# A change to a kernel

A Trainium2 kernel in raw Bass. Each change is traced through the code before it is run; then its result is given, and at the end why.

## The inputs

From the reference program:

~~~python
kernel_name = 'mk_early_fusion_d1_tok_img1024_r4_550f61'
~~~

The reference program's inputs, by name, type and shape:

~~~text
x: float32 [16, 3, 256, 256]
txt: float32 [16, 128, 256]
L0_tok_scharr: float32 [2, 1, 3, 3]
L0_attn_qkv_w: float32 [768, 256]
L0_attn_qkv_b: float32 [768]
L0_attn_proj_w: float32 [256, 256]
L0_attn_proj_b: float32 [256]
L0_ffn_gate_w: float32 [8, 256]
L0_ffn_gate_b: float32 [8]
L0_ffn_w1: float32 [8, 256, 352]
L0_ffn_b1: float32 [8, 352]
L0_ffn_w3: float32 [8, 256, 352]
L0_ffn_b3: float32 [8, 352]
L0_ffn_w2: float32 [8, 352, 256]
L0_ffn_b2: float32 [8, 256]
L0_ffn_sw1: float32 [256, 352]
L0_ffn_sb1: float32 [352]
L0_ffn_sw3: float32 [256, 352]
L0_ffn_sb3: float32 [352]
L0_ffn_sw2: float32 [352, 256]
L0_ffn_sb2: float32 [256]
~~~

## The kernel

This version passes the check below. Parts that the changes do not touch are left out, as marked.

~~~python
from contextlib import ExitStack
import concourse.bass as bass
from concourse import mybir
F32 = mybir.dt.float32
F16 = mybir.dt.float16
U32 = mybir.dt.uint32
I32 = mybir.dt.int32
ALU = mybir.AluOpType
ACT = mybir.ActivationFunctionType
AX = mybir.AxisListType.X
P = 128
IMG = 256
C = 256
KC = C // P
HEADS, HD = 16, 16
QUADS, G = 4, 4
WINDOW = 64
SCALE = HD ** -0.5
# ... lines 19 to 30 left out
BLK = 8
ORDER = (2, 3, 1, 0)
# ... lines 33 to 37 left out
def need(eng, sem, value):
    if not (isinstance(value, int) and value <= 0):
        eng.wait_ge(sem, value)
def program(nc, x, txt, scharr, qkv_w, qkv_b, proj_w, proj_b, gate_w, gate_b, w1, b1, w3, b3, w2, b2,
            sw1, sb1, sw3, sb3, sw2, sb2, k_ident, k_sel, k_own_dx, k_mask_a, k_mask_t, k_aug_k, k_turn_c,
            k_parity, k_before, k_tri, k_ebase, k_tile, out):
# ... lines 44 to 47 left out
    N = T * P
# ... lines 49 to 56 left out
    with ExitStack() as ctx:
        def sb(name, shape, dt=F32):
            return ctx.enter_context(nc.sbuf_tensor(name, shape, dt))
        ps = ctx.enter_context(nc.psum_tensor("ps", [P, 8, 512], F32))
        before = sb("before", [P, E, E])
# ... lines 62 to 82 left out
        tile_cum = sb("tile_cum", [1, E])
        tile_red = sb("tile_red", [1, 4, NT])
        tile_tab = sb("tile_tab", [1, 2, NT], I32)
        w1_h = sb("w1_h", [P, EA, KC, HID], F16)
        w1_l = sb("w1_l", [P, EA, KC, HID], F16)
        w3_h = sb("w3_h", [P, EA, KC, HID], F16)
        w3_l = sb("w3_l", [P, EA, KC, HID], F16)
        w2_h = sb("w2_h", [P, EA, HC, C], F16)
        w2_l = sb("w2_l", [P, EA, HC, C], F16)
        with ExitStack() as pa:
            def sa(name, shape, dt=F32):
                return pa.enter_context(nc.sbuf_tensor(name, shape, dt))
            stage = sa("stage", [P, 2 * NW + HC * C])
            nat = stage[:, 0:8 * C].rearrange("p (j c) -> p j c", c=C)
# ... lines 97 to 103 stand in the diff
            taps = sa("taps", [P, 6])
            conv_h = sa("conv_h", [P, 2, 32], F16)
            conv_l = sa("conv_l", [P, 2, 32], F16)
            strip = sa("strip", [P, 2, BLK, IMG], F16)
            bq4 = sa("bq4", [P, 6])
            bv = sa("bv", [P, C])
            pb = sa("pb", [P, C])
            gb = sa("gb", [P, E])
            qkvT_h = sa("qkvT_h", [P, KC, 3 * C], F16)
            qkvT_l = sa("qkvT_l", [P, KC, 3 * C], F16)
            projT_h = sa("projT_h", [P, KC, C], F16)
            projT_l = sa("projT_l", [P, KC, C], F16)
            gateT_h = sa("gateT_h", [P, KC, E], F16)
            gateT_l = sa("gateT_l", [P, KC, E], F16)
# ... lines 118 to 131 left out
            q_n = sa("q_n", [P, 2, N], F16)
            q_h = sa("q_h", [P, 2, 2, N], F16)
            q_l = sa("q_l", [P, 2, N], F16)
            k_h = sa("k_h", [P, 2, N], F16)
            k_l = sa("k_l", [P, 2, N], F16)
            v_pad = sa("v_pad", [P, T, HEADS, 2 * HD])
# ... lines 138 to 142 left out
            mx = sa("mx", [P, 2, T, P], F16)
            k_a = sa("k_a", [P, QUADS, N], F16)
            aug_r = sa("aug_r", [P, N], F16)
            prob = sa("prob", [P, 2, G, N])
            flat = prob[:, :, :, :].rearrange("p a g n -> p (a g n)")
# ... lines 148 to 184 left out
            xe_h = se("xe_h", [P, 2, KC, TW], F16)
            xe_l = se("xe_l", [P, 2, KC, TW], F16)
            yo = se("yo", [P, 2, 2, C])
            x2c = se("x2c", [P, 2, 2, KC, N], F16)
            h1c = se("h1c", [P, 2, T, C])
            yg = se("yg", [P, 2, T, 2, C])
            idxc = se("idxc", [P, 2, T, 2], U32)
            acc = se("acc", [P, 2, T, C])
            u3 = se("u3", [P, 2, N])
            prd = se("prd", [P, 2, N])
            hs = se("hs", [P, 2, N])
            hT_h = se("hT_h", [P, 2, HC, N], F16)
            hT_l = se("hT_l", [P, 2, HC, N], F16)
        s = {n: ctx.enter_context(nc.semaphore(n)) for n in (
# ... lines 199 to 205 stand in the diff
            "total", "padidx", "padsc", "tab", "tabc",
            "xg0", "xg1", "xT3", "xeh", "xel", "up", "u3", "prod", "silu", "hl", "yps", "yo", "st0", "st1",
            "cx0", "cx1", "ch0", "ch1", "idxc", "g0", "g1", "cup", "cu3", "cprod", "csilu", "chl", "cyps", "gated", "bgated",
            "cacc", "cfirst", "cdone", "co0", "co1")}
        N_CONST, N_CONST2 = 5, 8
        def mm3(out_ap, lh, ll, rh, rl, start, stop):
            nc.tensor.matmul(out_ap, lh, rh, start=start, stop=False)
            nc.tensor.matmul(out_ap, lh, rl, start=False, stop=False)
            return nc.tensor.matmul(out_ap, ll, rh, start=False, stop=stop)
        def row(v):
            return v.rearrange("(a n) -> a n", a=1)
        def rows_of(c):
            return P if c < HC - 1 else HLAST
        def bank_tiles(k):
            return ps[:, FB + k, :].rearrange("p (t d) -> p t d", t=2) if k == 0 else ps[:, FB + 1:FB + 2, 0:C]
        def own_half(v):
            return bass.AP(tensor=v.tensor, offset=v.offset, ap=[v.ap[0], v.ap[1], [4 * HD, HEADS // 2], [3 * HD, 2], [1, HD]])
# ... lines 223 to 230 left out
        def groups(eng, count, body, per=2, value=None):
            def group(j, end):
                seen = {}
                def read(at):
                    if at not in seen:
                        seen[at] = value(j + at)
                    return seen[at]
# ... lines 238 to 246 left out
        def _(sp):
# ... lines 248 to 259 left out
            def strips(n):
                sp.wait_ge(s["gray_st"], 64 + 32 * n + 32)
                for a in range(2):
                    for dx in range(3):
                        line = gray_d[a, 0:DXR, dx:dx + IMG]
                        src = bass.AP(tensor=line.tensor, offset=line.offset, ap=[line.ap[0], [32 * (IMG + 2), BLK], [1, IMG]])
                        sp.dma_start(strip[DXR * dx:DXR * (dx + 1), a], src).then_inc(s["strip"], 16)
            load_x(0)
            sp.dma_start(filt[:, :, :].rearrange("p j n -> p (j n)"), scharr.rearrange("a b c d -> b (a c d)").to_broadcast([P, 18])).then_inc(s["consts_f"], 16)
            for dst, src in ((sel, k_sel), (own_dx, k_own_dx)):
                sp.dma_start(dst[:], src).then_inc(s["consts_f"], 16)
# ... lines 271 to 274 left out
            sp.dma_start(nat[:, 0:6, :], qkv_w.rearrange("(j p) c -> p j c", p=P)).then_inc(s["nat_in"], 16)
            sp.dma_start(ident[:], k_ident).then_inc(s["nat_in"], 16)
            sp.dma_start(nat[:, 6:8, :], proj_w.rearrange("(j p) c -> p j c", p=P)).then_inc(s["nat_in"], 16)
            sp.dma_start(gate_n[:, :], gate_w).then_inc(s["nat_in"], 16)
            sp.dma_start(rows_qb[:, :], qkv_b.rearrange("(j p) -> j p", p=P)).then_inc(s["nat_in"], 16)
            sp.wait_ge(s["pads"], 2)
            for dst, be, bs in ((rows_b1, b1, sb1), (rows_b3, b3, sb3)):
                f = dst[:, :, :].rearrange("e c p -> e (c p)")
                sp.dma_start(f[0:E, 0:HID], be).then_inc(s["rb_in"], 16)
                sp.dma_start(f[E:EA, 0:HID], row(bs)).then_inc(s["rb_in"], 16)
            gray_out(0)
            load_x(1)
            load_txt(0)
# ... lines 288 to 294 stand in the diff
            for dst, src in ((before, k_before), (tri, k_tri), (ebase, k_ebase), (tile_no, k_tile)):
                sp.dma_start(dst[:], src).then_inc(s["consts2"], 16)
            sp.wait_ge(s["strip"], 96)
            gray_out(1)
            sp.wait_ge(s["conv"], 2)
            strips(1)
            def store(n):
                need(sp, s["h1s"], n + 1)
                sp.dma_start(h1_d[n], h1[:, :, :]).then_inc(s["h1_out"], 16)
                need(sp, s["x2l"], n + 1)
                sp.dma_start(x2_d[n], x2[:, :, :, :]).then_inc(s["x2_out"], 16)
            def swap(n, ch):
                sp.wait_ge(s["sum"], 4 * n + 2 * ch + 2)
                need(sp, s["lnd"], 2 * n + ch)
                need(sp, s["aof"], 2 * n + ch)
                for g in range(G):
                    lo, hi = slice(32 * g, 32 * g + HD), slice(32 * g + HD, 32 * g + 2 * HD)
# ... lines 312 to 322 stand in the diff
                    gray_out(i + 2)
# ... lines 324 to 331 stand in the diff
            def rows(dram, r):
                return dram[bass.ds(r, TW), :].rearrange("(t p) d -> p t d", p=P)
            sp.wait_ge(s["total"], 1)
            sp.wait_ge(s["scat"], 96 * B)
            sp.wait_ge(s["x2_out"], 16 * B)
            sp.wait_ge(s["h1_out"], 16 * B)
            sp.wait_ge(s["padidx"], 1)
            for e in range(E):
                behind = sp.value_load(pad_row[0:1, e:e + 1], min_val=0, max_val=E * REGION - TW)
                sp.dma_start(rows(xs_d, behind), zrow[:, :].rearrange("p (a c) -> p a c", a=1).to_broadcast([P, 2, C])).then_inc(s["padsc"], 16)
            sp.wait_ge(s["padsc"], 16 * E)
            sp.wait_ge(s["tab"], 1)
            def load_tile(j, par, used):
# ... lines 345 to 375 left out
        def _(pe):
# ... lines 377 to 403 left out
            def turn_rows(src, sem):
                for k in range(KC):
                    for t in range(T):
                        last = nc.tensor.transpose(ps[:, FB + k, t * P:(t + 1) * P], src[:, t, k * P:(k + 1) * P], ident[:, :])
                last.then_inc(sem, 1)
            def qk(n, c):
                for k in range(KC):
                    w = slice(c * P, (c + 1) * P)
                    last = mm3(ps[:, FB + (c < 2), 0:N], qkvT_h[:, k, w], qkvT_l[:, k, w], xT_h[:, k, :], xT_l[:, k, :],
                               k == 0, k == KC - 1)
                last.then_inc(s["qk"], 1)
            def by_rows(lh, ll, rh, rl, sem, tiles=range(T)):
                for t in tiles:
                    for k in range(KC):
                        r = slice(t * P, (t + 1) * P)
                        last = mm3(ps[:, FB + t // 2, (t % 2) * C:(t % 2 + 1) * C], lh[:, k, r], ll[:, k, r],
                                   rh[:, k], rl[:, k], k == 0, k == KC - 1)
                if t == T - 1:
                    last.then_inc(sem, 1)
# ... lines 423 to 429 stand in the diff
                                     start=False, stop=False, skip_group_check=True)
                for t in range(T):
                    for f in range(2):
                        n0 = t * P + HALF * f
                        lo = max(0, n0 - WINDOW)
                        for g in ORDER:
                            r = slice(32 * g, 32 * g + 32)
                            last = nc.tensor.matmul(ps[HALF * f:HALF * (f + 1), g, (t + 1) * P - (n0 + HALF - lo):(t + 1) * P], q_h[r, pr, c, n0:n0 + HALF],
                                                    k_h[r, c, lo:n0 + HALF], start=False, stop=True, skip_group_check=True)
                last.then_inc(s["smax"], 1)
            def masks(heads):
                for g in heads:
                    nc.tensor.matmul(ps[:, g, 0:N], ident_h[:, :], mask_t[:, :].rearrange("p (a w) -> p a w", a=1).to_broadcast([P, T, P]),
                                     start=True, stop=False, skip_group_check=True)
            def masks_and_turn(n, q):
                pe.wait_ge(s["mx"], 8 * n + 2 * q + 1)
                masks((2, 3))
                pe.wait_ge(s["mx"], 8 * n + 2 * q + 2)
                masks((0, 1))
                for t in range(T):
                    last = nc.tensor.matmul(ps[:, t, N:512], mx[:, q % 2, t, :], ident_h[:, :], start=False, stop=True, skip_group_check=True)
                last.then_inc(s["mxT"], 1)
# ... lines 452 to 458 stand in the diff
                            m0 = j * P + HALF * f
                            w = min(P, N - m0)
                            km, qn = slice(m0, m0 + HALF), slice(m0, m0 + w)
                            for g in ORDER:
                                r = slice(32 * g, 32 * g + 32)
                                kk, qq = ((k_h[r, c, km], q_h[r, pr, c, qn]), (k_l[r, c, km], q_h[r, pr, c, qn]), (k_a[r, q, km], aug_r[r, qn]))[step]
                                last = nc.tensor.matmul(ps[HALF * f:HALF * (f + 1), g, j * P:j * P + w], kk, qq, start=False, stop=step == 2,
                                                        skip_group_check=True)
# ... lines 467 to 473 stand in the diff
                        w = min(P, N - m0)
                        for g in range(G):
                            last = nc.tensor.matmul(ps[32 * g:32 * g + 32, 4 + f, m0:m0 + w], v_pad[HALF * f:HALF * (f + 1), j, head_of(q, g), :],
                                                    prob[HALF * f:HALF * (f + 1), q % 2, g, j * P:j * P + w], start=True, stop=True,
                                                    skip_group_check=True)
                last.then_inc(s["av"], 1)
            def gate(n):
                for t in range(T):
                    for k in range(KC):
                        r = slice(t * P, (t + 1) * P)
                        last = mm3(ps[:, FB + 1, C + t * E:C + (t + 1) * E], x2[:, 0, k, r], x2[:, 1, k, r], gateT_h[:, k, :], gateT_l[:, k, :],
                                   k == 0, k == KC - 1)
                last.then_inc(s["lg"], 1)
# ... lines 487 to 498 left out
                turn_rows(xn1, s["xT"])
            def value(tiles):
                by_rows(xT_h, xT_l, qkvT_h[:, :, 2 * C:], qkvT_l[:, :, 2 * C:], s["vps"], tiles)
            def tail_logits(n):
                pe.wait_ge(s["x2l"], n + 1)
                gate(n)
            conv(0, 0)
            conv(0, 1)
            pe.wait_ge(s["edge"], 2)
            front_x(0)
            pe.wait_ge(s["xTl"], 1)
            qk(0, 2)
            qk(0, 0)
            pe.wait_ge(s["k_lo"], 1)
# ... lines 513 to 519 stand in the diff
                smax(i, 0)
                if back1:
                    attend(i - 1, 3)
                pe.wait_ge(s["k_lo"], 2 * i + 2)
                pe.wait_ge(s["q_lo"], 2 * i + 2)
                value(range(2))
                masks_and_turn(i, 0)
                value(range(2, T))
                scores(i, 0)
                pe.wait_ge(s["vaug"], 2 * i + 2)
                if back2:
                    position(i - 2)
                if not last:
                    conv(i + 1, 0)
                smax(i, 1)
                attend(i, 0)
                if back2:
                    pe.wait_ge(s["pp"], i - 1)
                if not last:
                    conv(i + 1, 1)
                masks_and_turn(i, 1)
                scores(i, 1)
                if not last:
                    pe.wait_ge(s["edge"], 2 * i + 4)
# ... lines 544 to 550 stand in the diff
                    pe.wait_ge(s["h1"], 2 * i)
                if not last:
                    front_x(i + 1)
                masks_and_turn(i, 2)
                scores(i, 2)
                if not last:
                    pe.wait_ge(s["xTl"], i + 2)
                    qk(i + 1, 2)
                    qk(i + 1, 0)
                smax(i, 3)
                attend(i, 2)
                if not last:
                    pe.wait_ge(s["k_lo"], 2 * i + 3)
                    pe.wait_ge(s["q_lo"], 2 * i + 3)
                if back1:
                    pe.wait_ge(s["xn2"], i)
                    turn_rows(xn2[:, 1 - par], s["xT2"])
                masks_and_turn(i, 3)
                scores(i, 3)
                if back1:
                    tail_logits(i - 1)
                if not last:
                    qk(i + 1, 3)
                if back1:
# ... lines 575 to 581 stand in the diff
            pe.wait_ge(s["pp"], B - 1)
            pe.wait_ge(s["aol"], 2 * B)
            by_rows(aoT_h, aoT_l, projT_h, projT_l, s["pj"])
            pe.wait_ge(s["h1"], 2 * B)
            pe.wait_ge(s["xn2"], B)
            turn_rows(xn2[:, (B - 1) % 2], s["xT2"])
            tail_logits(B - 1)
            pe.wait_ge(s["lgs"], B)
            position(B - 1)
            pe.wait_ge(s["pp"], B)
            nc.tensor.matmul(ps[:, 0, 0:E], tri[:, 1, :], counts[:, :], start=True, stop=True).then_inc(s["total"], 1)
            pe.wait_ge(s["tab"], 1)
            pe.wait_ge(s["w_lo"], 4 * EA)
            def turn_tile(n, par, nth):
# ... lines 596 to 611 left out
            def down(n, par, t, e, names):
                for c in range(HC):
                    m = rows_of(c)
                    r = slice(t * P, (t + 1) * P)
# ... lines 616 to 663 left out
        def _(act):
# ... lines 665 to 674 left out
            for j in range(8):
                for k in range(KC):
                    at = j * KC + k
                    dst = qkvT_h[:, k, j * P:(j + 1) * P] if j < 6 else projT_h[:, k, (j - 6) * P:(j - 5) * P]
                    nc.scalar.mul(dst, ps[:, at // 4, P * (at % 4):P * (at % 4 + 1)], SCALE if j < 2 else 1.0)
# ... lines 680 to 685 left out
            def root(n, k):
# ... lines 687 to 691 left out
                nc.scalar.activation(rstd[:, k, :], lnv[:, k, :], ACT.Exp, scale=-0.5).then_inc(s["rst" + tag], 1)
            def norm_rows(n, k, src, dst, done):
                act.wait_ge(s["nmr" + str(k + 1)], n + 1)
                for t in range(T):
                    last = nc.scalar.activation(dst[:, t, :], src[:, t, :], ACT.Identity, scale=nwt[:, k, t:t + 1], bias=nmr[:, k, t:t + 1])
                last.then_inc(done, 1)
            def norm1_rows(n):
                need(act, s["xT"], n)
                norm_rows(n, 0, h, xn1, s["xn1"])
            def norm2_rows(n, par):
                need(act, s["scat"], 96 * n - 96)
                norm_rows(n, 1, h1, xn2[:, par], s["xn2"])
            def xt_high(n):
                act.wait_ge(s["xT"], n + 1)
                need(act, s["vps"], n)
# ... lines 707 to 731 stand in the diff
                nc.scalar.copy(sums[:, q % 2, :], ps[:, 4, 0:N]).then_inc(s["low"], 1)
            def row_sums(n, ch):
                act.wait_ge(s["swap"], 256 * (2 * n + ch + 1))
                need(act, s["aof"], 2 * n + ch)
                nc.scalar.activation(rd[:, :], den[:, :], ACT.Ln).then_inc(s["lnd"], 1)
                act.wait_ge(s["lnd"], 2 * n + ch + 1)
                nc.scalar.activation(rd[:, :], rd[:, :], ACT.Exp, scale=-1.0).then_inc(s["rd"], 1)
            def ao_high(n, ch):
                act.wait_ge(s["aof"], 2 * n + ch + 1)
                need(act, s["pj"], n)
                nc.scalar.copy(aoT_h[:, ch, :], aof[:, :]).then_inc(s["aoh"], 1)
            def x2_high(n):
                act.wait_ge(s["xT2"], n + 1)
                need(act, s["x2_out"], 16 * n)
                nc.scalar.copy(x2[:, 0], ps[:, FB:FB + 2, 0:N]).then_inc(s["x2h"], 1)
            def gate_exp(n):
                act.wait_ge(s["lgs"], n + 1)
                nc.scalar.activation(rex[:, :, :], lgs[:, :, :], ACT.Exp).then_inc(s["rexp"], 1)
            gray_high(1)
            root(0, 0)
            norm1_rows(0)
            xt_high(0)
# ... lines 754 to 766 stand in the diff
                low_part(i, 0)
                if back1:
                    row_sums(i - 1, 1)
                if back1:
                    ao_high(i - 1, 1)
                softmax_exp(i, 1)
                if not last:
                    root(i + 1, 0)
                if after_next(i):
                    gray_high(i + 2)
                if not last:
                    norm1_rows(i + 1)
                low_part(i, 1)
                if not last:
                    xt_high(i + 1)
                softmax_exp(i, 2)
                if back1:
                    root(i - 1, 1)
                if not last:
                    k_out(i + 1, 0)
                if back1:
# ... lines 788 to 797 stand in the diff
                softmax_exp(i, 3)
                ao_high(i, 0)
                if back1:
                    gate_exp(i - 1)
            images(act, body)
            low_part(B - 1, 3)
            row_sums(B - 1, 1)
            ao_high(B - 1, 1)
            root(B - 1, 1)
            norm2_rows(B - 1, 1)
            x2_high(B - 1)
            gate_exp(B - 1)
            act.wait_ge(s["tab"], 1)
            def up_bias(n, par, c, e, width, nm):
# ... lines 812 to 856 left out
        def _(dve):
# ... lines 858 to 866 left out
            nc.vector.scalar_tensor_tensor(gray, gray, GRAY_R, xin[:, :, 1], ALU.mult, ALU.add).then_inc(s["gsum0"], 1)
            dve.wait_ge(s["gsum0"], 1)
            nc.vector.scalar_tensor_tensor(gray, xin[:, :, 2], GRAY_B, gray, ALU.mult, ALU.add).then_inc(s["gray"], 1)
# ... lines 870 to 876 left out
            link(nc.vector.tensor_reduce(taps[:, :], tap_f[:, :, :], AX, ALU.add))
            link(nc.vector.tensor_scalar(taps[:, :], taps[:, :], 0.5 * GRAY_W[1], None, ALU.mult))
            for q in range(2):
                link(nc.vector.tensor_scalar(conv_f[:, q, :], sel[:, 0, :], taps[:, 3 * q:3 * q + 1], None, ALU.mult))
                for dy in (1, 2):
                    link(nc.vector.scalar_tensor_tensor(conv_f[:, q, :], sel[:, dy, :], taps[:, 3 * q + dy:3 * q + dy + 1], conv_f[:, q, :], ALU.mult, ALU.add))
# ... lines 883 to 887 left out
            for j in range(8):
                for k in range(KC):
                    at = j * KC + k
                    w = slice(j * P, (j + 1) * P) if j < 6 else slice((j - 6) * P, (j - 5) * P)
                    lo, hi = (qkvT_l, qkvT_h) if j < 6 else (projT_l, projT_h)
                    ins = nc.vector.scalar_tensor_tensor(lo[:, k, w], ps[:, at // 4, P * (at % 4):P * (at % 4 + 1)], SCALE if j < 2 else 1.0,
# ... lines 894 to 897 left out
            def edge_sum(n, f):
# ... lines 899 to 901 left out
                nc.vector.tensor_reduce(h[:, f, :], ps[:, FB + f, :].rearrange("p (q w) -> p w q", q=2), AX, ALU.add, apply_absolute_value=True
                                        ).then_inc(s["edge"], 1)
            def norm_stats(n, k, src):
                tag = str(k + 1)
                need(dve, s["var" + tag], n)
                for t in range(T):
                    ins = nc.vector.bn_stats(stats[:, k, t, :], src[:, t, :])
# ... lines 909 to 914 left out
            def norm_scale(n, k):
# ... lines 916 to 920 left out
                nc.vector.scalar_tensor_tensor(nwt[:, k, :], mv[:, k, :, 1], eps[:, 0:1], nwt[:, k, :], ALU.add, ALU.mult).then_inc(s["nwt" + tag], 1)
                dve.wait_ge(s["nwt" + tag], 3 * n + 2)
                nc.vector.tensor_scalar(nwt[:, k, :], nwt[:, k, :], -0.5, 1.5, ALU.mult, ALU.add).then_inc(s["nwt" + tag], 1)
# ... lines 924 to 934 left out
            def v_out(n):
                dve.wait_ge(s["vps"], n + 1)
                need(dve, s["av"], 4 * n)
                for k, (t0, t1) in enumerate(((0, 2), (2, T))):
                    nc.vector.tensor_tensor(own_half(v_pad[:, t0:t1]), bank_tiles(k).rearrange("p t (a r d) -> p t a r d", a=HEADS // 2, r=2),
                                            bv[:, :].rearrange("p (b a r d) -> p b a r d", b=1, a=HEADS // 2, r=2).to_broadcast(
                                                [P, t1 - t0, HEADS // 2, 2, HD]),
                                            ALU.add).then_inc(s["vaug"], 1)
            def q_low(n, c):
                dve.wait_ge(s["q_ev"], 2 * n + c + 1)
                nc.vector.scalar_tensor_tensor(q_l[:, c, :], ps[:, FB + 1, 0:N], bq4[:, c:c + 1], q_n[:, c, :],
                                               ALU.add, ALU.subtract).then_inc(s["q_lo"], 1)
            def k_low(n, c):
                dve.wait_ge(s["k_hi"], 2 * n + c + 1)
                need(dve, s["st"], 4 * n + 2 * c - 2)
                nc.vector.scalar_tensor_tensor(k_l[:, c, :], ps[:, FB, 0:N], bq4[:, 2 + c:3 + c], k_h[:, c, :],
                                               ALU.add, ALU.subtract).then_inc(s["k_lo"], 1)
            def row_max(n, q):
                need(dve, s["mxT"], 4 * n + q - 1)
                pr = q % 2
                col = HD * (1 - pr)
                dve.wait_ge(s["smax"], 4 * n + q + 1)
                for g in (2, 0):
                    nc.vector.tensor_reduce(mx[:, pr].rearrange("p t (g r) -> p g t r", g=G)[:, g:g + 2, :, col],
                                            ps[:, g:g + 2, 0:N].rearrange("p g (t w) -> p g t w", t=T), AX, ALU.max).then_inc(s["mx"], 1)
            def augment(n, q):
                dve.wait_ge(s["mxT"], 4 * n + q + 1)
                dve.wait_ge(s["q_lo"], 2 * n + q // 2 + 1)
                need(dve, s["st"], 4 * n + q)
                nc.vector.scalar_tensor_tensor(aug_r[:, :].rearrange("p (t w) -> p t w", t=T), q_l[:, q // 2, :].rearrange("p (t w) -> p t w", t=T),
                                               parity[:, q % 2:q % 2 + 1], ps[:, 0:T, N:512], ALU.mult, ALU.subtract).then_inc(s["aug"], 1)
            def total(n, q):
                dve.wait_ge(s["low"], 4 * n + q + 1)
                nc.vector.tensor_tensor(sums[:, q % 2, HALF:N], ps[:, 5, HALF:N], sums[:, q % 2, HALF:N], ALU.add).then_inc(s["sum"], 1)
# ... lines 969 to 972 left out
            def residual(n, par):
# ... lines 974 to 976 left out
                for k, (t0, t1) in enumerate(((0, 2), (2, T))):
                    nc.vector.tensor_tensor(h1[:, t0:t1, :], bank_tiles(k), hp[:, par, t0:t1, :], ALU.add).then_inc(s["h1"], 1)
# ... lines 979 to 1000 left out
            def route_scores(n):
                then = routing(n, 1)
                dve.wait_ge(s["rexp"], n + 1)
                then(nc.vector.tensor_reduce(rsum[:, :], rex[:, :, :], AX, ALU.add))
                then(nc.vector.reciprocal(rinv[:, :], rsum[:, :]))
                then(nc.vector.tensor_tensor(score[:, :, :], rex[:, :, :], per_tile(rinv[:, :], E), ALU.mult))
                then(nc.vector.tensor_tensor(biased[:, :, :], score[:, :, :], gb[:, :].rearrange("p (a e) -> p a e", a=1).to_broadcast([P, T, E]), ALU.add))
                for t in range(T):
                    bi = biased[:, t, :]
                    other = bi.rearrange("p (a e) -> p a e", a=1).to_broadcast([P, E, E])
                    own = bi.rearrange("p (e a) -> p e a", a=1).to_broadcast([P, E, E])
                    nc.vector.tensor_tensor(cmp1[:, t], other, own, ALU.is_gt)
                    ins = nc.vector.tensor_tensor(cmp2[:, t], other, own, ALU.is_equal)
                then(ins)
            def route_choice(n):
# ... lines 1016 to 1018 left out
                then(nc.vector.tensor_tensor(cmp1[:, :, :, :], cmp1[:, :, :, :], cmp2[:, :, :, :], ALU.add))
                then(nc.vector.tensor_reduce(rank[:, :, :], cmp1[:, :, :, :], AX, ALU.add))
# ... lines 1021 to 1025 left out
                then(nc.vector.tensor_reduce(wts[:, bass.ds(n * T, T), :] if not isinstance(n, int) else wts[:, n * T:(n + 1) * T, :],
                                             pickw[:, :, :, :], AX, ALU.add))
# ... lines 1028 to 1035 left out
            def slots(n):
                then = placing(n, 0)
                dve.wait_ge(s["pos"], n + 1)
                then(nc.vector.tensor_tensor(slot[:, :, :], ps[:, FB + 1, N:N + T * E].rearrange("p (t e) -> p t e", t=T),
                                             ebase[:, :].rearrange("p (a e) -> p a e", a=1).to_broadcast([P, T, E]), ALU.add))
                nc.vector.tensor_tensor(pickw[:, :, 0, :], pick[:, :, 0, :], slot[:, :, :], ALU.mult)
                nc.vector.tensor_tensor(pickw[:, :, 1, :], pick[:, :, 1, :], slot[:, :, :], ALU.mult)
                then(nc.vector.tensor_reduce(chosen_n[:, :], chosen[:, :, :].rearrange("p t e -> p e t"), AX, ALU.add))
                nc.vector.tensor_tensor(counts[:, :], counts[:, :], chosen_n[:, :], ALU.add).then_inc(s["pp"], 1)
            def places(n):
                then = placing(n, 2)
                then(nc.vector.tensor_reduce(slot_f[:, :, :], pickw[:, :, :, :], AX, ALU.add))
# ... lines 1048 to 1051 left out
            dve.wait_ge(s["vz"], 1)
# ... lines 1053 to 1058 left out
            dve.wait_ge(s["consts"], 16 * N_CONST)
# ... lines 1060 to 1125 left out
            nc.vector.tensor_tensor(pad_row[:, :], ps[0:1, 0, 0:E], ebase[0:1, :], ALU.add).then_inc(s["padidx"], 1)
            shift_by = TW.bit_length() - 1
            link(nc.vector.tensor_scalar(tile_i[:, :], tot, float(TW - 1), None, ALU.add))
# ... lines 1129 to 1131 left out
            for e in range(1, E):
                link(nc.vector.tensor_tensor(tile_cum[:, e:e + 1], tile_cum[:, e - 1:e], tile_f[0:1, e:e + 1], ALU.add))
# ... lines 1134 to 1138 left out
            link(nc.vector.tensor_reduce(tile_red[:, 0, :], tile_cmp[:, :, :], AX, ALU.add))
            link(nc.vector.tensor_reduce(tile_red[:, 1, :], tile_mul[:, :, :], AX, ALU.add))
# ... lines 1141 to 1146 left out
            link(nc.vector.tensor_tensor(tile_red[:, 3, :], tile_red[:, 3, :], tile_red[:, 1, :], ALU.add))
# ... lines 1148 to 1150 left out
            link(nc.vector.tensor_scalar(back[:, :], tile_f[:, :], float(TW), float(-REGION), ALU.mult, ALU.add))
# ... lines 1152 to 1154 left out
            link(nc.vector.tensor_reduce(place[:, :, :], moved[:, :, :, :].rearrange("p e n k -> p n k e"), AX, ALU.add))
            link(nc.vector.tensor_copy(dest[:, :, :], place[:, :, :]))
            def times(n, par, c, e, width, nm):
# ... lines 1158 to 1163 left out
                nc.vector.scalar_tensor_tensor(prd[0:m, o, 0:width], ps[0:m, 2 * o + 1, 0:width], bias, u3[0:m, o, 0:width],
                                               ALU.add, ALU.mult).then_inc(s[nm + "prod"], 1)
# ... lines 1166 to 1175 left out
            def tile_out(n, par, t, e):
                dve.wait_ge(s["yps"], 2 * n + t + 1)
                if t == 0 and not (isinstance(n, int) and n < 2):
                    dve.wait_ge(s[f"st{par}"], in_slot(n - 2, par))
                nc.vector.tensor_tensor(yo[:, par, t, :], ps[:, 4 + t, 0:C], b2b[:, bass.ds(e, 1), :].rearrange("p a n -> p (a n)"),
                                        ALU.add).then_inc(s["yo"], 1)
# ... lines 1182 to 1217 left out
            def body_c(n, par, last):
                for t in range(T):
# ... lines 1220 to 1226 left out
                    nc.vector.tensor_tensor(acc[:, par, t, :], ps[:, 4 + t, 0:C], h1c[:, par, t, :], ALU.add).then_inc(s["cacc"], 1)
# ... lines 1228 to 1231 left out
                for k in range(2):
                    for t in range(T):
                        w = wts[:, bass.ds(n * T + t, 1), k] if not isinstance(n, int) else wts[:, n * T + t:n * T + t + 1, k]
                        ins = nc.vector.scalar_tensor_tensor(acc[:, par, t, :], yg[:, par, t, k, :], w, acc[:, par, t, :], ALU.mult, ALU.add)
                    if k == 0:
                        ins.then_inc(s["cfirst"], 1)
                        dve.wait_ge(s["cfirst"], n + 1)
                ins.then_inc(s["cdone"], 1)
                if not (isinstance(n, int) and n + 2 >= B):
                    fetch_idx(n + 2, par)
            groups(dve, B, body_c)
        @block.gpsimd
        def _(pool):
            gates = []
            def gate():
# ... lines 1247 to 1252 stand in the diff
                gate()
                nc.gpsimd.tensor_scalar(gray, gray, GRAY_R, None, ALU.mult)
                nc.gpsimd.tensor_scalar(xin[:, :, 2], xin[:, :, 2], GRAY_B, None, ALU.mult).then_inc(s["gsum"], 1)
                pool.wait_ge(s["gsum"], 2 * n - 1)
# ... lines 1257 to 1266 stand in the diff
                need(pool, s["h1"], 2 * n - 2)
                nc.gpsimd.tensor_tensor(hp[:, par], h[:, :, :], pb[:, :].rearrange("p (a c) -> p a c", a=1).to_broadcast([P, T, C]),
                                        ALU.add).then_inc(s["hp"], 1)
            def shared_bias(n):
                pool.wait_ge(s["xn2"], n + 1)
                nc.gpsimd.tensor_tensor(h1[:, :, :], h1[:, :, :], sb2b[:, :].rearrange("p (a c) -> p a c", a=1).to_broadcast([P, T, C]),
                                        ALU.add).then_inc(s["h1s"], 1)
            def ao_low(n, ch):
                pool.wait_ge(s["aoh"], 2 * n + ch + 1)
                need(pool, s["pj"], n)
                nc.gpsimd.tensor_tensor(aoT_l[:, ch, :], aof[:, :], aoT_h[:, ch, :], ALU.subtract).then_inc(s["aol"], 1)
            def gray_low(n):
                pool.wait_ge(s["gray_hi"], n + 1)
                nc.gpsimd.tensor_tensor(gray_hl[:, 1, :, 1:IMG + 1], gray, gray_hl[:, 0, :, 1:IMG + 1], ALU.subtract).then_inc(s["gray_lo"], 1)
# ... lines 1281 to 1287 left out
            def weights_in(e):
                a1, a3, a2 = (sw1, sw3, sw2) if e == E else (w1[e], w3[e], w2[e])
                d = stage
                for dst, hi, src in ((d[:, 0:NW].rearrange("p (k n) -> p k n", k=KC), w1_h[:, e], a1.rearrange("(k p) n -> p k n", p=P)),
# ... lines 1292 to 1294 left out
                    pool.dma_start(dst, src).then_inc(s["w_in"], 16)
                    pool.dma_start(hi, src).then_inc(s["w_in"], 16)
            def weights_split(e, nth, half):
                d = stage
                if half == 0:
                    pool.wait_ge(s["w_in"], 128 * (nth + 1))
                    for w_h, w_l, at in ((w1_h, w1_l, 0), (w3_h, w3_l, NW)):
                        nc.gpsimd.tensor_tensor(w_l[:, e], d[:, at:at + NW].rearrange("p (k n) -> p k n", k=KC), w_h[:, e], ALU.subtract
                                                ).then_inc(s["w_lo"], 1)
                else:
                    nc.gpsimd.tensor_tensor(w2_l[:, e, 0:2], d[:, 2 * NW:2 * NW + 2 * C].rearrange("p (k n) -> p k n", k=2), w2_h[:, e, 0:2], ALU.subtract
                                            ).then_inc(s["w_lo"], 1)
                    nc.gpsimd.tensor_tensor(w2_l[0:HLAST, e, 2], d[0:HLAST, 2 * NW + 2 * C:2 * NW + 3 * C], w2_h[0:HLAST, e, 2], ALU.subtract
                                            ).then_inc(s["w_lo"], 1)
# ... lines 1309 to 1315 stand in the diff
                    ao_low(i - 1, 1)
                if e is not None:
                    weights_split(e, e + 1, 1)
                    if e + 1 < E:
                        weights_in(e + 1)
                if after_next(i):
                    to_gray(i + 2)
                if not last:
                    plus_bias(i + 1, 1 - par)
                if after_next(i):
                    gray_low(i + 2)
                if back2:
                    scatter(i - 2, par)
# ... lines 1329 to 1336 stand in the diff
            pool.wait_ge(s["setup_t"], 1)
            weights_in(E)
# ... lines 1339 to 1345 stand in the diff
            for i in range(B):
                body(i, i % 2, i >= 1, i >= 2, i == B - 1, i if i < E else None)
            ao_low(B - 1, 1)
            scatter(B - 2, 0)
            shared_bias(B - 1)
            scatter(B - 1, 1)
            pool.wait_ge(s["tab"], 1)
            def body_b(j, par, last):
                pool.wait_ge(s["yo"], 2 * j + 2)
                need(pool, s["bgated"], j)
                gate().then_inc(s["bgated"], 1)
                pool.dma_start(ys_d[bass.ds(j * TW, TW), :].rearrange("(t p) d -> p t d", p=P), yo[:, par]).then_inc(s[f"st{par}"], 16)
            groups(pool, NT, body_b)
# ... lines 1359 to 1378 left out
def shape_constants(B, T, E):
# ... lines 1380 to 1408 left out
    aug_k = np.zeros((p, QUADS, T * p), np.float16)
    turn_c = np.zeros((p, 2, T, p), np.float16)
    m = np.arange(T * p)
    for g in range(G):
        for q in range(QUADS):
            r = 32 * g + HD * (1 - q % 2)
            sl = slopes[head_of(q, g)]
            aug_k[r, q] = 1
            for j, a in enumerate(parts(sl * m)):
                aug_k[r + 1 + j, q] = a
            for j, a in enumerate(parts(-sl * np.ones(1))):
                aug_k[r + 4 + j, q] = a
        for pr in range(2):
            r = 32 * g + HD * (1 - pr)
            turn_c[:, pr, :, r + 1:r + 4] = -1
            turn_c[:, pr, :, r + 4:r + 7] = -m.reshape(T, p).T[:, :, None]
    par = ((i[:, None] // HD) % 2 == np.arange(2)[None, :]).astype(np.float32)
    before = np.broadcast_to((np.arange(E)[None, :] < np.arange(E)[:, None]).astype(np.float32), (p, E, E)).copy()
# ... lines 1427 to 1432 left out
    return [("ident", eye), ("sel", sel), ("own_dx", own_dx), ("mask_a", mask_a), ("mask_t", mask_t), ("aug_k", aug_k),
            ("turn_c", turn_c), ("parity", par), ("before", before), ("tri", tri), ("ebase", ebase), ("tile", tile)]
# ... lines 1435 to 1451 left out
~~~

## The check

Each version is built for the chip and then run in the instruction-level simulator with its race detector on. The run must end, and the outputs must be finite and agree with the reference within bounds. A version can fail by a data race, a semaphore race, a deadlock, NaN or inf, wrong values, a read of memory that it has not written, or a refusal by the build. The simulator fills memory that was never written with NaN and refuses most reads of bytes that still belong to an earlier tile. The race detector takes semaphore waits and drains, with what follows from them, as order. Queue order serves between TensorE's matmuls and transposes, except in the row-tile case below; on another engine it does not order a compute instruction's write after an earlier compute instruction's read, whatever the distance. It also counts as data races, when nothing orders them, two engines on one PSUM bank and 32-partition quadrant, reads included; two matmuls from different row tiles of one tiling mode into one bank and quadrant; and two Pool instructions in which different Q7 cores both read or both write the same 16 partitions, the cores being counted from each operand's start partition. A wait on an engine's compute instruction covers its earlier compute instructions. Most reads of SBUF or PSUM bytes last written under another tensor's name are refused, padding included.

## Change 1, to the kernel above

~~~diff
--- before.py
+++ after.py
@@ -97,7 +97,6 @@
             ident_h = sa("ident_h", [P, P], F16)
             mask_a = sa("mask_a", [P, HEADS, 2, P], F16)
             mask_t = sa("mask_t", [P, P], F16)
-            aug_k = sa("aug_k", [P, QUADS, N], F16)
             parity = sa("parity", [P, 2])
             filt = sa("filt", [P, 6, 3])
             own_dx = sa("own_dx", [P, 3])
@@ -199,7 +198,7 @@
             "consts", "consts2", "consts_f", "nat_in", "rb_in", "pads", "ones", "ident_h", "setup_t", "setup_h", "setup_l",
             "bias_done", "filt_done", "chain", "w_in", "w_hi", "w_lo",
             "x_in", "txt_in", "gsum", "gsum0", "gray", "gray_hi", "gray_lo", "gray_z", "gray_st", "strip", "conv", "edge", "hp", "var1", "rst1", "xn1", "xT", "xTh", "xTl",
-            "qk", "q_ev", "vps", "vaug", "q_hi", "k_hi", "q_lo", "k_lo", "k_m", "k_au", "smax", "mx", "mxT", "low", "sum", "swap", "aug", "st", "exp", "av",
+            "qk", "q_ev", "vps", "vaug", "q_hi", "k_hi", "q_lo", "k_lo", "k_au", "smax", "mx", "mxT", "low", "sum", "swap", "aug", "st", "exp", "av",
             "vz", "nwt1", "nwt2", "nws1", "nws2", "nmr1", "nmr2", "lnv1", "lnv2", "lnd", "rd", "aof", "aoh", "aol", "pj", "h1", "var2", "rst2", "xn2", "xT2", "x2h", "x2l",
             "lg", "lgs", "rexp", "chosen", "pos", "rt", "pp", "idx", "h1s", "h1_out", "x2_out", "scat",
             "stat1", "stat2",
@@ -288,7 +287,7 @@
             for dst, src in ((mask_a, k_mask_a), (mask_t, k_mask_t)):
                 sp.dma_start(dst[:], src).then_inc(s["consts"], 16)
             strips(0)
-            for dst, src in ((parity, k_parity), (aug_k, k_aug_k), (mx, k_turn_c)):
+            for dst, src in ((parity, k_parity), (k_a, k_aug_k), (mx, k_turn_c)):
                 sp.dma_start(dst[:], src).then_inc(s["consts"], 16)
             for dst, src in ((bv, row(qkv_b[2 * C:3 * C])), (pb, row(proj_b)), (sb2b, row(sb2)), (gb, row(gate_b))):
                 sp.dma_start(dst[:, :], src.to_broadcast([P, src.shape[1]])).then_inc(s["consts2"], 16)
@@ -312,11 +311,23 @@
                     for dst, src in ((den[lo, :], sums[hi, 0, :]), (den[hi, :], sums[lo, 1, :]),
                                      (num[lo, :], sums[lo, 0, :]), (num[hi, :], sums[hi, 1, :])):
                         sp.dma_start(dst, src).then_inc(s["swap"], 16)
+            def halves(n, c):
+                sp.wait_ge(s["q_ev"], 2 * n + c + 1)
+                for pr in range(2):
+                    for g in range(G):
+                        own = slice(32 * g + HD * pr, 32 * g + HD * (pr + 1))
+                        sp.dma_start(q_h[own, pr, c, :], q_n[own, c, :]).then_inc(s["q_hi"], 16)
+                sp.wait_ge(s["k_hi"], 2 * n + c + 1)
+                for pr in range(2):
+                    for g in range(G):
+                        own = slice(32 * g + HD * pr, 32 * g + HD * (pr + 1))
+                        sp.dma_start(k_a[own, 2 * c + pr, :], k_h[own, c, :]).then_inc(s["k_au"], 16)
             def body(i, par, back1, back2, last):
                 if not last:
                     load_txt(i + 1)
                 if after_next(i):
                     load_x(i + 2)
+                halves(i, 1)
                 if back1:
                     swap(i - 1, 1)
                 if after_next(i):
@@ -324,8 +335,13 @@
                 swap(i, 0)
                 if after_next(i):
                     strips(i + 2)
+                if not last:
+                    halves(i + 1, 0)
                 if back1:
                     store(i - 1)
+            sp.wait_ge(s["vz"], 2)
+            sp.wait_ge(s["consts"], 16 * N_CONST)
+            halves(0, 0)
             images(sp, body)
             swap(B - 1, 1)
             store(B - 1)
@@ -423,7 +439,7 @@
             def smax(n, q):
                 c, pr = q // 2, q % 2
                 for at, g in enumerate(ORDER):
-                    need(pe, s["exp"], 16 * n + 4 * q - 3 + at)
+                    need(pe, s["exp"], 8 * n + 2 * q - 1 + at // 2)
                     nc.tensor.matmul(ps[:, g, 0:P], ident_h[:, :], mask_a[:, head_of(q, g), 0, :], start=True, stop=False, skip_group_check=True)
                     nc.tensor.matmul(ps[:, g, P:N], ident_h[:, :],
                                      mask_a[:, head_of(q, g), 1, :].rearrange("p (a w) -> p a w", a=1).to_broadcast([P, T - 1, P]),
@@ -452,7 +468,7 @@
             def scores(n, q):
                 c, pr = q // 2, q % 2
                 pe.wait_ge(s["aug"], 4 * n + q + 1)
-                pe.wait_ge(s["k_au"], 2 * n + c + 1)
+                pe.wait_ge(s["k_au"], 128 * (2 * n + c + 1))
                 for step in range(3):
                     for j in range(T):
                         for f in range(2):
@@ -467,7 +483,7 @@
                 last.then_inc(s["st"], 1)
             def attend(n, q):
                 need(pe, s["sum"], 4 * n + q)
-                pe.wait_ge(s["exp"], 16 * n + 4 * q + G)
+                pe.wait_ge(s["exp"], 8 * n + 2 * q + 2)
                 for j in range(T):
                     for f in range(2):
                         m0 = j * P + HALF * f
@@ -513,7 +529,7 @@
             pe.wait_ge(s["q_lo"], 1)
             qk(0, 3)
             qk(0, 1)
-            pe.wait_ge(s["q_hi"], 2)
+            pe.wait_ge(s["q_hi"], 128)
             pe.wait_ge(s["consts"], 16 * N_CONST)
             pe.wait_ge(s["consts2"], 16 * N_CONST2)
             def body(i, par, back1, back2, last):
@@ -544,7 +560,7 @@
                 if back1:
                     pe.wait_ge(s["aol"], 2 * i)
                     by_rows(aoT_h, aoT_l, projT_h, projT_l, s["pj"])
-                pe.wait_ge(s["q_hi"], 4 * i + 4)
+                pe.wait_ge(s["q_hi"], 128 * (2 * i + 2))
                 smax(i, 2)
                 attend(i, 1)
                 if back1:
@@ -575,7 +591,7 @@
                     pe.wait_ge(s["lgs"], i)
                 if not last:
                     qk(i + 1, 1)
-                    pe.wait_ge(s["q_hi"], 4 * i + 6)
+                    pe.wait_ge(s["q_hi"], 128 * (2 * i + 3))
             images(pe, body)
             attend(B - 1, 3)
             position(B - 2)
@@ -707,25 +723,18 @@
                 nc.scalar.copy(xT_h[:, :, :], ps[:, FB:FB + 2, 0:N]).then_inc(s["xTh"], 1)
             def k_out(n, c):
                 act.wait_ge(s["qk"], 4 * n + 2 * c + 1)
+                need(act, s["k_au"], 128 * (2 * n + c - 1))
                 nc.scalar.activation(k_h[:, c, :], ps[:, FB, 0:N], ACT.Identity, bias=bq4[:, 2 + c:3 + c]).then_inc(s["k_hi"], 1)
             def q_out(n, c):
                 act.wait_ge(s["qk"], 4 * n + 2 * c + 2)
                 need(act, s["q_lo"], 2 * n + c - 1)
+                need(act, s["q_hi"], 128 * (2 * n + c - 1))
                 nc.scalar.activation(q_n[:, c, :], ps[:, FB + 1, 0:N], ACT.Identity, bias=bq4[:, c:c + 1]).then_inc(s["q_ev"], 1)
-            def q_high(n, c):
-                act.wait_ge(s["q_ev"], 2 * n + c + 1)
-                for pr in range(2):
-                    nc.scalar.activation(q_h[:, pr, c], q_n[:, c, :], ACT.Copy, scale=parity[:, pr:pr + 1]).then_inc(s["q_hi"], 1)
-            def k_mask(n, c):
-                act.wait_ge(s["k_hi"], 2 * n + c + 1)
-                for pr in range(2):
-                    last = nc.scalar.activation(k_a[:, 2 * c + pr, :], k_h[:, c, :], ACT.Copy, scale=parity[:, pr:pr + 1])
-                last.then_inc(s["k_m"], 1)
             def softmax_exp(n, q):
                 act.wait_ge(s["st"], 4 * n + q + 1)
                 need(act, s["av"], 4 * n + q - 1)
-                for g in ORDER:
-                    nc.scalar.activation(prob[:, q % 2, g, :], ps[:, g, 0:N], ACT.Exp).then_inc(s["exp"], 1)
+                for g in (2, 0):
+                    nc.scalar.activation(prob[:, q % 2, g:g + 2, :], ps[:, g:g + 2, 0:N], ACT.Exp).then_inc(s["exp"], 1)
             def low_part(n, q):
                 act.wait_ge(s["av"], 4 * n + q + 1)
                 need(act, s["swap"], 256 * (2 * n + q // 2))
@@ -754,13 +763,9 @@
             act.wait_ge(s["consts"], 16 * N_CONST)
             k_out(0, 0)
             q_out(0, 0)
-            q_high(0, 0)
-            k_mask(0, 0)
             def body(i, par, back1, back2, last):
                 k_out(i, 1)
                 q_out(i, 1)
-                q_high(i, 1)
-                k_mask(i, 1)
                 if back1:
                     low_part(i - 1, 3)
                 softmax_exp(i, 0)
@@ -788,10 +793,7 @@
                     norm2_rows(i - 1, 1 - par)
                 if not last:
                     q_out(i + 1, 0)
-                    q_high(i + 1, 0)
                 row_sums(i, 0)
-                if not last:
-                    k_mask(i + 1, 0)
                 low_part(i, 2)
                 if back1:
                     x2_high(i - 1)
@@ -1247,6 +1249,7 @@
                 gates.append(len(gates))
                 return nc.gpsimd.tensor_tensor(one_p[:, gates[-1]:gates[-1] + 1], zero[:, :], zero[:, :], ALU.add)
             nc.gpsimd.memset(v_pad[:, :, :, :], 1.0).then_inc(s["vz"], 1)
+            nc.gpsimd.memset(q_h[:, :, :, :], 0.0).then_inc(s["vz"], 1)
             pool.wait_ge(s["ones"], 1)
             def to_gray(n):
                 pool.wait_ge(s["x_in"], 32 * n + 32)
@@ -1257,10 +1260,6 @@
                 nc.gpsimd.tensor_tensor(gray, gray, xin[:, :, 1], ALU.add).then_inc(s["gsum"], 1)
                 pool.wait_ge(s["gsum"], 2 * n)
                 nc.gpsimd.tensor_tensor(gray, gray, xin[:, :, 2], ALU.add).then_inc(s["gray"], 1)
-            def k_aug(n, c):
-                pool.wait_ge(s["k_m"], 2 * n + c + 1)
-                nc.gpsimd.tensor_tensor(k_a[:, 2 * c:2 * c + 2, :], k_a[:, 2 * c:2 * c + 2, :], aug_k[:, 2 * c:2 * c + 2, :], ALU.add
-                                        ).then_inc(s["k_au"], 1)
             def plus_bias(n, par):
                 pool.wait_ge(s["edge"], 2 * n + 2)
                 pool.wait_ge(s["txt_in"], 16 * n + 16)
@@ -1309,7 +1308,6 @@
                     pool.wait_ge(s["w_lo"], 4 * (nth + 1))
             PP_ = 4
             def body(i, par, back1, back2, last, e):
-                k_aug(i, 1)
                 if e is not None:
                     weights_split(e, e + 1, 0)
                 if back1:
@@ -1329,8 +1327,6 @@
                 ao_low(i, 0)
                 if back1:
                     shared_bias(i - 1)
-                if not last:
-                    k_aug(i + 1, 0)
             gray_low(0)
             to_gray(1)
             gray_low(1)
@@ -1339,7 +1335,6 @@
             pool.wait_ge(s["consts2"], 16 * N_CONST2)
             pool.wait_ge(s["consts"], 16 * N_CONST)
             plus_bias(0, 0)
-            k_aug(0, 0)
             weights_split(E, 0, 0)
             weights_split(E, 0, 1)
             weights_in(0)
~~~

### Trace

**Step 1. Hunks in order.**
- `aug_k` buffer removed ([P, QUADS, N] F16).
- Semaphore `k_m` removed.
- SP loads `k_aug_k` into `k_a` instead, on `consts`.
- New SP function `halves(n, c)`: 8 DMAs `q_n`→`q_h` on `q_hi`, 8 DMAs `k_h`→`k_a` on `k_au`. It is called before the loop for (0,0), in the body for (i,1), and later for (i+1,0). SP waits on `vz` 2 and `consts`.
- PE: `smax` and `attend` thresholds on `exp` halved; `k_au` and `q_hi` thresholds scaled to 128 per half.
- ACT: `k_out` waits on `k_au`, `q_out` on `q_hi`; `q_high` and `k_mask` removed; `softmax_exp` makes two activations over two banks each.
- Pool: memset of `q_h`, second increment of `vz`; `k_aug` and its calls removed.

**Step 2. Do the constant rows of `k_a` survive?** `aug_k` rows are `r = 32 * g + HD * (1 - q % 2)` onward, in the other half. `halves` writes `32 * g + HD * pr` for quad `2 * c + pr`, the own half. The old sum was k times parity plus the constant, with zero constants in the own half. The new contents are equal. `consts` still has five loads (mask_a, mask_t, parity, k_a, mx), matching `N_CONST = 5`. SP waits for all 80 before the first partial write, so the load and the overwrites are ordered.

**Step 3. Zeros in `q_h`.** The memset covers the whole tensor, and `halves` writes only own rows from `q_n`, F16 to F16, so no casting DMA arises on SP. `sp.wait_ge(s["vz"], 2)` orders the memset before the first write. DVE's wait on `vz` 1 is for `v_pad`; the first increment comes from that memset and the second from a later Pool instruction. All eight cores must finish an instruction before it completes, so value 1 stands for the first memset. Closed.

**Step 4. `exp` counts.** There are two increments per quad, eight per image. `smax(n, q)` over ORDER (2,3,1,0): `at` 0 and 1 need 8n+2q-1, the previous quad's first activation over banks 2 and 3. `at` 2 and 3 need 8n+2q, covering banks 0 and 1. For n=0, q=0 the values are -1, -1, 0, 0 and `need` skips them. For n=0, q=1 they are 1, 1, 2, 2. `attend` needs 8n+2q+2, both activations. The two-bank operand `ps[:, g:g+2, 0:N]` has partitions in dim 0 and is a legal ScalarE read; the DVE maximum uses the same slice form. Counts agree.

**Step 5. Write after read on `q_h` and `k_a`.** Can `halves(i+1, 0)` overwrite rows that PE still reads? It waits on `q_ev` 2i+3, set by `q_out(i+1, 0)`, which waits on `qk` 4i+6. That increment is `qk(i+1, 0)`, issued after `scores(i, 2)`, hence after the last readers of c=0 in `scores(i, 1)`. The `k_hi` path is through `qk(i+1, 2)`, also after `scores(i, 2)`. For c=1, `qk(i+1, 3)` and `qk(i+1, 1)` follow `scores(i, 3)`. Matmuls complete in order, so these data hazards close.

**Step 6. Sources `q_n` and `k_h`.** `q_out(n, c)` needs `q_hi` 128*(2n+c-1), the total through the half two calls back, the one that read the same slot. For n=0 both calls pass without a wait: c=0 gives -128 and c=1 gives 0. `k_out` has the same numbers with `k_au`. This sets a distance of two: two successive batches may be in flight at once.

**Step 7. Can a threshold be met by the wrong increments?** Follow `q_hi` from the start:
- `halves(0, 0)` on SP waits on `q_ev` 1 and issues eight DMAs, total 128. It waits on `k_hi` 1 and issues eight on `k_au`. It never waits for completion.
- SP enters body 0: `load_txt(1)`, perhaps `load_x(2)` (their inner lines are left out; they concern other inputs), then `halves(0, 1)`, which waits on `q_ev` 2.
- `q_ev` 2 comes from `q_out(0, 1)`, requiring `qk` 4. PE issues `qk(0, 3)` and `qk(0, 1)` before `pe.wait_ge(s["q_hi"], 128)`. So `q_ev` 2 does not depend on PE passing that wait.
- ACT's `need(act, s["q_hi"], 128 * 0)` is empty. `k_out(0, 1)` is likewise free.

So `halves(0, 1)` can issue its q DMAs while some of the first eight are unfinished. The wait for 128 can then be met by, say, seven finished DMAs of batch 0 plus 16 increments from batch 1. Does the queue save this? The Trainium skill's DMA page says completion is not FIFO per issuing engine, and that two in-flight DMAs sharing one semaphore can satisfy a wait early. Nothing closes the suspicion.

**Step 8. `k_au` and later trips.** `scores(0, 0)` waits on `k_au` 128. The second batch's k DMAs need only `q_ev` 2 and `k_hi` 2, neither depending on `k_au` 128. The same mixing is possible. In a middle trip i=1, `halves(1, 1)` waits on `q_ev` 4. `q_out(1, 1)` needs `q_hi` 256, through `halves(0, 1)`, not 384. PE issues `qk(1, 1)` before its wait on 384, so batch (1, 0) is again not proved complete when batch (1, 1) starts. At the last image the final batch has no successor, so only earlier waits suffer.

**Step 9. How does `swap` compare?** `swap` puts 16 DMAs on one semaphore, but waits on `lnd` 2n+ch, and `lnd` follows ACT's wait on the full `swap` count. Batches there are separated. `halves` has no such link.

**Step 10. Deadlock.** SP stalls in `halves(i, 1)` on work ACT does at the start of body i, before it needs `swap(i-1, 1)`. In `halves(i+1, 0)` SP waits on `q_out(i+1, 0)`, which precedes `row_sums(i, 0)`. The preceding norm of image i-1 depends on `swap(i-1, 1)`, already issued. `store(i-1)` comes later, but `x2_high(i-1)` needs only the store of i-2. No cycle is seen in the printed lines.

**Step 11. Weighing.** Layout, zeros, counts, reuse distances and liveness hold. The fault is the single cumulative `q_hi` (and `k_au`) with two successive DMA batches unordered between them, first at PE's wait on `q_hi` 128. An early release would also let PE read unfinished rows, but the root and first report should be that the wait can be met by different increments. The forecast is a semaphore race.

Verdict before the run: it fails with a semaphore race (chance of passing: 8 in 100).

### Result

The version failed with a semaphore race.

~~~text
SemaphoreRace: SP (I-138) increments semaphore 140:q_hi from 128 to 144 and is not ordered after PE (I-2035)'s wait for it >= 128, which can be met by SP (I-114) (incremented it to 16), SP (I-115) (incremented it to 32), SP (I-116) (incremented it to 48), SP (I-117) (incremented it to 64), SP (I-118) (incremented it to 80), SP (I-119) (incremented it to 96), SP (I-120) (incremented it to 112), SP (I-121) (incremented it to 128) and also by SP (I-115) (incremented it to 32), SP (I-116) (incremented it to 48), SP (I-117) (incremented it to 64), SP (I-118) (incremented it to 80), SP (I-119) (incremented it to 96), SP (I-120) (incremented it to 112), SP (I-121) (incremented it to 128) and this update: on hardware the wait may pass after either.
~~~

## Trying a fix

Step 7 found it: I-114 to I-121 are `halves(0, 0)`'s eight `q_hi` increments, and I-138, from 128 to 144, is `halves(0, 1)`'s first, able to replace I-114's. SP must see each batch complete before the next; step 8's `k_au` needs the same.

~~~diff
--- before.py
+++ after.py
@@ -314,4 +314,5 @@
             def halves(n, c):
                 sp.wait_ge(s["q_ev"], 2 * n + c + 1)
+                need(sp, s["q_hi"], 128 * (2 * n + c))
                 for pr in range(2):
                     for g in range(G):
@@ -319,4 +320,5 @@
                         sp.dma_start(q_h[own, pr, c, :], q_n[own, c, :]).then_inc(s["q_hi"], 16)
                 sp.wait_ge(s["k_hi"], 2 * n + c + 1)
+                need(sp, s["k_au"], 128 * (2 * n + c))
                 for pr in range(2):
                     for g in range(G):
~~~

Before batch 2n+c each new wait asks for exactly the 128 increments of every earlier batch, so later increments follow all those that any PE or ACT wait counted. The DMAs awaited are already issued and depend on nothing further, so no deadlock cycle is added. `need` skips the first batch. The main risk is a second fault that the first one hid, such as an order once supplied by the removed ACT and Pool calls in left-out lines. Chance of passing: 85 in 100.

The patched version passed the check.

The run confirms that both added `need` waits together clear the reported race and leave none that the check sees; the patched version was not run on a chip. The patch cures the fault, since SP holds each batch until the earlier ones have landed. It gives up two batches of one kind in flight, and SP's later DMAs queue behind the wait. The `k_au` hunk was not tested alone, so its need is unproven.

## Why change 1 failed

The rule comes from the Trainium skill's DMA page and from the check: completion is not FIFO per issuing engine, so two batches in flight on one semaphore can meet a wait early. An increment is safe when it is ordered after the wait or after the increments that the wait counted.

Before the change `q_hi` was raised by ACT in `q_high` and `k_au` by Pool in `k_aug`, one compute instruction after another on one engine, so a later increment could not stand in for an earlier one.

A chip would be harmed too: PE could start `smax(0, 0)` while one `q_h` slice still holds zeros. Not run.

The trace in hindsight. Steps 7 and 8 decided it, and step 7 holds against the message. The recounts agree: thresholds -128 and 0 for image 0, 256 against 384 in the middle trip, and `exp` values 1, 1, 2, 2 for q=1. Step 7 took the left-out inner lines of `load_txt` and `load_x` to add no order after PE's wait; the message bears that out. Step 8's second fault on `k_au` is in no message and was not run alone; the patched version gives `k_au` the same wait on the earlier batches. It keeps the partial writes into `k_a`, the zeroed `q_h` and the two-bank `Exp`, which settles the doubts of steps 2 to 4 and the liveness question of step 10 for the simulator.

To carry over. When compute-engine increments are replaced by batches of DMAs on one cumulative semaphore, check for each wait that the next batch on that semaphore cannot be issued until the wait has been met or the batches that it counts have completed. A reuse guard two batches back does not give that unless each alternating slot has its own semaphore.
